# Boundary masks for the shifted feature maps: filling moved from the Pool engine to the Vector engine, with the semaphores that went with it

A Trainium2 kernel in raw Bass, reviewed for correctness before it was run.

## The reference

~~~python
import numpy as np
import jax
import jax.numpy as jnp
def _softmax(x, axis=-1):
    return jax.nn.softmax(x, axis=axis)
def _gelu(x):
    return jax.nn.gelu(x, approximate=True)
def _silu(x):
    return jax.nn.silu(x)
def _sigmoid(x):
    return jax.nn.sigmoid(x)
def _layernorm(x, axis=-1, eps=1e-05):
    m = jnp.mean(x, axis=axis, keepdims=True)
    v = jnp.var(x, axis=axis, keepdims=True)
    return (x - m) / jnp.sqrt(v + eps)
def _scatter_add(tgt, idx, src, axis=0):
    return tgt.at[idx].add(src)
def _segment_sum(src, seg, n):
    return jax.ops.segment_sum(src, seg, n)
kernel_name = 'mk_conv_preact_d1_conv_nchw128_r4_0f927a'
def setup_inputs(seed: int=0):
    np.random.seed(seed)
    _w = jnp.asarray
    def _rec_inputs():
        import jax
        import jax.numpy as jnp
        _gk = jax.random.key(seed)
        x = -0.0003929 + 0.9999 * jax.random.normal(jax.random.fold_in(_gk, 1), (2, 32, 64, 64), jnp.float32)
        return x
    x = _rec_inputs()
    def _L0_conv_setup():
        import jax, jax.numpy as jnp
        import numpy as np
        from jax import lax
        BN_EPS = 0.001
        BN_S = float(1.0 / np.sqrt(1.0 + BN_EPS))
        DN = ('NCHW', 'OIHW', 'NCHW')
        def conv3(x, w, stride):
            return lax.conv_general_dilated(x, w, (stride, stride), [(1, 1), (1, 1)], dimension_numbers=DN)
        def conv1x1(x, w, stride):
            return lax.conv_general_dilated(x, w, (stride, stride), [(0, 0), (0, 0)], dimension_numbers=DN)
        def deconv2(x, w):
            n, c, h, wd = x.shape
            y = jnp.einsum('nchw,cokl->nohkwl', x, w)
            return y.reshape(n, w.shape[1], 2 * h, 2 * wd)
        def basic_block(x, w1, w2, stride=1, ds=None):
            out = jax.nn.relu(conv3(x, w1, stride) * BN_S)
            out = conv3(out, w2, 1) * BN_S
            identity = conv1x1(x, ds, stride) * BN_S if ds is not None else x
            return jax.nn.relu(out + identity)
        key = jax.random.key(seed)
        ks = jax.random.split(key, 18)
        D = 32
        w33 = lambda k: jax.random.normal(k, (D, D, 3, 3), jnp.float32) * 0.04
        w11 = lambda k: jax.random.normal(k, (D, D, 1, 1), jnp.float32) * 0.12
        wT = lambda k: jax.random.normal(k, (D, D, 2, 2), jnp.float32) * 0.06
        return {'x': jax.random.normal(ks[0], (2, D, 64, 64), jnp.float32), 'e0b0c1': w33(ks[1]), 'e0b0c2': w33(ks[2]), 'e0b1c1': w33(ks[3]), 'e0b1c2': w33(ks[4]), 'e1b0c1': w33(ks[5]), 'e1b0c2': w33(ks[6]), 'e1b0ds': w11(ks[7]), 'e1b1c1': w33(ks[8]), 'e1b1c2': w33(ks[9]), 'e2b0c1': w33(ks[10]), 'e2b0c2': w33(ks[11]), 'e2b0ds': w11(ks[12]), 'e2b1c1': w33(ks[13]), 'e2b1c2': w33(ks[14]), 'dec0w': wT(ks[15]), 'dec1w': wT(ks[16])}
    _L0_conv_all = _L0_conv_setup()
    _L0_conv_in = {k: v for k, v in _L0_conv_all.items() if k in ('e0b0c1', 'e0b0c2', 'e0b1c1', 'e0b1c2', 'e1b0c1', 'e1b0c2', 'e1b0ds', 'e1b1c1', 'e1b1c2', 'e2b0c1', 'e2b0c2', 'e2b0ds', 'e2b1c1', 'e2b1c2', 'dec0w', 'dec1w')}
    del _L0_conv_all
    return {'x': x, 'L0_conv_e0b0c1': _L0_conv_in['e0b0c1'], 'L0_conv_e0b0c2': _L0_conv_in['e0b0c2'], 'L0_conv_e0b1c1': _L0_conv_in['e0b1c1'], 'L0_conv_e0b1c2': _L0_conv_in['e0b1c2'], 'L0_conv_e1b0c1': _L0_conv_in['e1b0c1'], 'L0_conv_e1b0c2': _L0_conv_in['e1b0c2'], 'L0_conv_e1b0ds': _L0_conv_in['e1b0ds'], 'L0_conv_e1b1c1': _L0_conv_in['e1b1c1'], 'L0_conv_e1b1c2': _L0_conv_in['e1b1c2'], 'L0_conv_e2b0c1': _L0_conv_in['e2b0c1'], 'L0_conv_e2b0c2': _L0_conv_in['e2b0c2'], 'L0_conv_e2b0ds': _L0_conv_in['e2b0ds'], 'L0_conv_e2b1c1': _L0_conv_in['e2b1c1'], 'L0_conv_e2b1c2': _L0_conv_in['e2b1c2'], 'L0_conv_dec0w': _L0_conv_in['dec0w'], 'L0_conv_dec1w': _L0_conv_in['dec1w']}
def reference(x, L0_conv_e0b0c1, L0_conv_e0b0c2, L0_conv_e0b1c1, L0_conv_e0b1c2, L0_conv_e1b0c1, L0_conv_e1b0c2, L0_conv_e1b0ds, L0_conv_e1b1c1, L0_conv_e1b1c2, L0_conv_e2b0c1, L0_conv_e2b0c2, L0_conv_e2b0ds, L0_conv_e2b1c1, L0_conv_e2b1c2, L0_conv_dec0w, L0_conv_dec1w):
    import jax
    import jax.numpy as jnp
    def _L0_conv_ref(x, e0b0c1, e0b0c2, e0b1c1, e0b1c2, e1b0c1, e1b0c2, e1b0ds, e1b1c1, e1b1c2, e2b0c1, e2b0c2, e2b0ds, e2b1c1, e2b1c2, dec0w, dec1w):
        import jax, jax.numpy as jnp
        import numpy as np
        from jax import lax
        BN_EPS = 0.001
        BN_S = float(1.0 / np.sqrt(1.0 + BN_EPS))
        DN = ('NCHW', 'OIHW', 'NCHW')
        def conv3(x, w, stride):
            return lax.conv_general_dilated(x, w, (stride, stride), [(1, 1), (1, 1)], dimension_numbers=DN)
        def conv1x1(x, w, stride):
            return lax.conv_general_dilated(x, w, (stride, stride), [(0, 0), (0, 0)], dimension_numbers=DN)
        def deconv2(x, w):
            n, c, h, wd = x.shape
            y = jnp.einsum('nchw,cokl->nohkwl', x, w)
            return y.reshape(n, w.shape[1], 2 * h, 2 * wd)
        def basic_block(x, w1, w2, stride=1, ds=None):
            out = jax.nn.relu(conv3(x, w1, stride) * BN_S)
            out = conv3(out, w2, 1) * BN_S
            identity = conv1x1(x, ds, stride) * BN_S if ds is not None else x
            return jax.nn.relu(out + identity)
        x = basic_block(x, e0b0c1, e0b0c2)
        x = basic_block(x, e0b1c1, e0b1c2)
        f0 = x
        x = basic_block(x, e1b0c1, e1b0c2, stride=2, ds=e1b0ds)
        x = basic_block(x, e1b1c1, e1b1c2)
        f1 = x
        x = basic_block(x, e2b0c1, e2b0c2, stride=2, ds=e2b0ds)
        x = basic_block(x, e2b1c1, e2b1c2)
        x = (jax.nn.relu(deconv2(x, dec0w) * BN_S) + f1) * BN_S
        x = (jax.nn.relu(deconv2(x, dec1w) * BN_S) + f0) * BN_S
        return x
    def _gn(v, G=32, eps=1e-05):
        B_, C_, H_, W_ = v.shape
        g = v.reshape(B_, G, C_ // G, H_, W_)
        m = jnp.mean(g, axis=(2, 3, 4), keepdims=True)
        s = jnp.var(g, axis=(2, 3, 4), keepdims=True)
        return ((g - m) / jnp.sqrt(s + eps)).reshape(v.shape)
    def _ln_c(v, eps=1e-06):
        m = jnp.mean(v, axis=1, keepdims=True)
        s = jnp.var(v, axis=1, keepdims=True)
        return (v - m) / jnp.sqrt(s + eps)
    def _ln_t(v, eps=1e-05):
        m = jnp.mean(v, axis=-1, keepdims=True)
        s = jnp.var(v, axis=-1, keepdims=True)
        return (v - m) / jnp.sqrt(s + eps)
    def _to_tokens(v):
        B_, C_, H_, W_ = v.shape
        return v.reshape(B_, C_, H_ * W_).transpose(0, 2, 1)
    def _from_tokens(t, like):
        B_, C_, H_, W_ = like.shape
        return t.transpose(0, 2, 1).reshape(B_, C_, H_, W_)
    x = x + _L0_conv_ref(_gn(x), L0_conv_e0b0c1, L0_conv_e0b0c2, L0_conv_e0b1c1, L0_conv_e0b1c2, L0_conv_e1b0c1, L0_conv_e1b0c2, L0_conv_e1b0ds, L0_conv_e1b1c1, L0_conv_e1b1c2, L0_conv_e2b0c1, L0_conv_e2b0c2, L0_conv_e2b0ds, L0_conv_e2b1c1, L0_conv_e2b1c2, L0_conv_dec0w, L0_conv_dec1w)
    return x
_drawn_inputs = setup_inputs
def setup_inputs(seed=0):
    import zlib
    import numpy as np
    out = dict(_drawn_inputs(seed))
    spreads = {}
    factors = {'L0_conv_e1b0c1': 3.184,
     'L0_conv_e1b0c2': 2.812,
     'L0_conv_e1b1c1': 4.951,
     'L0_conv_e1b1c2': 4.057,
     'L0_conv_e2b0c1': 8.0,
     'L0_conv_e2b0c2': 8.0,
     'L0_conv_e2b0ds': 8.0,
     'L0_conv_e2b1c1': 8.0,
     'L0_conv_e2b1c2': 8.0,
     'L0_conv_dec0w': 7.486}
    for name, (base, spread) in spreads.items():
        noise = np.random.default_rng([zlib.crc32(name.encode()), seed]).standard_normal(out[name].shape)
        drawn = base * np.exp(spread * noise) if base else spread * noise
        out[name] = jnp.asarray(drawn.astype(out[name].dtype))
    for name, factor in factors.items():
        out[name] = (out[name] * factor).astype(out[name].dtype)
    return out
~~~

## The kernel before

This version failed with a data race:

~~~text
RaceCondition: Serialization hazard (Pool instruction with Q7 core 0 writing SBUF partitions 64-79 then Pool instruction with Q7 core 4 writing SBUF partitions 64-79): the earlier instruction is Pool instruction #21 and engine Pool is only synchronized with Pool instructions through #19 when the current instruction issues; two Q7 cores both reading, or both writing, the same 16 SBUF partitions at the same time can corrupt data and hang the Pool engine (seen on trn2 hardware). Make the Pool engine wait for the earlier instruction's completion before it issues the current one.
Earlier instruction:
I-113 :  PL Memset out=[dt.float32@inside0_set+72896:[[1122, 64], [1, 34]]] mode=Const constant=0 
Current instruction:
I-114 :  PL Memset out=[dt.float32@inside0_set+33:[[1122, 128], [34, 33]]] mode=Const constant=0 
~~~

~~~python
from contextlib import ExitStack
import concourse.bass as bass
from concourse import mybir
F32 = mybir.dt.float32
F32R = mybir.dt.float32r
ACT = mybir.ActivationFunctionType
ALU = mybir.AluOpType
IMAGES, CH, SIDE = 2, 32, 64
P = 4 * CH
BLOCKS = [SIDE // 2, SIDE // 4, SIDE // 8]
FRONT = [2, 2, 1]
EVEN_ROWS = [f + b + 1 for f, b in zip(FRONT, BLOCKS)]
EVEN_COLS = [38, 22, 12]
ODD_ROWS = [b + 1 for b in BLOCKS]
ODD_COLS = [b + 2 for b in BLOCKS]
BN_SCALE = float(1.0 / (1.0 + 0.001) ** 0.5)
GN_EPS = 1e-5
BANK = 512
BANKS = 8
STATS = 6
RAW_SLOTS = 4
RELU_SLOTS = 4
WEIGHTS = [
    ("e0b0c1", 4, BN_SCALE), ("e0b0c2", 4, BN_SCALE), ("e0b1c1", 4, BN_SCALE), ("e0b1c2", 4, BN_SCALE),
    ("e1b0c1", 9, BN_SCALE), ("e1b0c2", 4, BN_SCALE), ("e1b0ds", 4, BN_SCALE),
    ("e1b1c1", 4, BN_SCALE), ("e1b1c2", 4, BN_SCALE),
    ("e2b0c1", 9, BN_SCALE), ("e2b0c2", 4, BN_SCALE), ("e2b0ds", 4, BN_SCALE),
    ("e2b1c1", 4, BN_SCALE), ("e2b1c2", 4, BN_SCALE),
    ("dec0w", 4, BN_SCALE), ("dec1w", 4, BN_SCALE ** 3),
]
W_INDEX = {name: k for k, (name, _, _) in enumerate(WEIGHTS)}
class Stage:
    def __init__(self, name, kind, level, rows, residual=None, shortcut=None):
        self.name, self.kind, self.level, self.rows = name, kind, level, rows
        self.residual, self.shortcut = residual, shortcut
        if kind == "dec1":
            self.total = 2
            return
        self.total = ODD_ROWS[level] if kind in ("odd", "down") else BLOCKS[level]
STAGES = [
    Stage("e0b0c1", "odd", 0, 11),
    Stage("e0b0c2", "even", 0, 16, residual="normed"),
    Stage("e0b1c1", "odd", 0, 11),
    Stage("e0b1c2", "even", 0, 16, residual="block0"),
    Stage("e1b0c1", "down", 1, 17),
    Stage("e1b0c2", "even", 1, 16, shortcut="e1b0ds"),
    Stage("e1b1c1", "odd", 1, 17),
    Stage("e1b1c2", "even", 1, 16, shortcut="identity"),
    Stage("e2b0c1", "down", 2, 9),
    Stage("e2b0c2", "even", 2, 8, shortcut="e2b0ds"),
    Stage("e2b1c1", "odd", 2, 9),
    Stage("e2b1c2", "even", 2, 8, shortcut="identity"),
    Stage("dec0w", "dec0", 1, 16),
    Stage("dec1w", "dec1", 0, 1),
]
class Piece:
    def __init__(self, stage, index, image, row, rows):
        self.stage, self.index, self.image, self.row, self.rows = stage, index, image, row, rows
def cut_pieces():
    pieces = []
    for s, stage in enumerate(STAGES):
        for image in range(IMAGES):
            for row in range(0, stage.total, stage.rows):
                pieces.append(Piece(s, len(pieces), image, row, min(stage.rows, stage.total - row)))
    return pieces
PIECES = cut_pieces()
MAPPED = [p for p in PIECES if STAGES[p.stage].kind != "dec1"]
NORM_ROWS = 16
NORM_PIECES = BLOCKS[0] // NORM_ROWS
def produced(stage, image, last_row):
    done = [p.index for p in PIECES if p.stage == stage and p.image == image and p.row <= last_row]
    return max(done) + 1
def last_row_read(piece):
    stage = STAGES[piece.stage]
    end = piece.row + piece.rows - 1
    if stage.kind == "odd":
        return min(end, BLOCKS[stage.level] - 1)
    if stage.kind == "down":
        return min(2 * end, BLOCKS[stage.level - 1] - 1)
    if stage.kind == "even":
        return end + 1
    return BLOCKS[2] - 1 if stage.kind == "dec0" else BLOCKS[1] - 1
def build(nc, x, consts, weights, out):
    ctx = ExitStack()
    with ctx:
        def sb(name, shape, dt=F32):
            return ctx.enter_context(nc.sbuf_tensor(name, shape, dt))
        def sem(name):
            return ctx.enter_context(nc.semaphore(name))
        x_sb = sb("x_sb", [P, IMAGES, 32, 32])
        normed = sb("normed", [P, IMAGES, 32, 32])
        block0 = sb("block0", [P, IMAGES, 32, 32])
        skip0 = sb("skip0", [P, IMAGES, 32, 32])
        skip1 = sb("skip1", [P, IMAGES, 4, 8, 8])
        result = sb("result", [P, IMAGES, 4, 16, 16])
        even = [sb(f"even{v}", [P, 2, IMAGES, EVEN_ROWS[v], EVEN_COLS[v]], F32R) for v in range(3)]
        odd = [sb(f"odd{v}", [P, 2, IMAGES, ODD_ROWS[v], ODD_COLS[v]], F32R) for v in range(3)]
        up = sb("up", [P, 2, IMAGES, 16, 16], F32R)
        inside = [sb(f"inside{v}", [P, ODD_ROWS[v], ODD_COLS[v]]) for v in range(3)]
        relu = sb("relu", [P, RELU_SLOTS, BANK])
        raw = sb("raw", [P, RAW_SLOTS, 9, P])
        w_sb = [sb(f"w_{n}", [P, 2, m, P], F32R) for n, m, _ in WEIGHTS]
        const_sb = sb("const_sb", [P, 2 * P + 4])
        same_channel = const_sb[:, 0:P]
        eye = const_sb[:, P:2 * P]
        quad_mask = const_sb[:, 2 * P:2 * P + 4]
        eye_r = sb("eye_r", [P, P], F32R)
        stats = sb("stats", [P, IMAGES, NORM_PIECES, STATS])
        spread = sb("spread", [P, IMAGES, 4, NORM_PIECES * STATS])
        all_stats = sb("all_stats", [P, IMAGES, 4 * NORM_PIECES * STATS])
        moments = sb("moments", [P, IMAGES, 2])
        scratch = sb("scratch", [P, IMAGES, 8])
        psum = ctx.enter_context(nc.psum_tensor("psum", [P, BANKS, BANK], F32))
        const_loaded = sem("const_loaded")
        x_loaded = [[sem(f"x_loaded{i}_{h}") for h in range(NORM_PIECES)] for i in range(IMAGES)]
        w_loaded = [sem(f"w_loaded_{n}") for n, _, _ in WEIGHTS]
        zeros_set = sem("zeros_set")
        inside_ones = sem("inside_ones")
        inside_set = sem("inside_set")
        eye_ready = sem("eye_ready")
        norm_step = sem("norm_step")
        stats_spread = sem("stats_spread")
        stats_summed = sem("stats_summed")
        variance = sem("variance")
        deviation = sem("deviation")
        norm_ready = sem("norm_ready")
        norm_hi = sem("norm_hi")
        norm_lo = sem("norm_lo")
        w_hi = sem("w_hi")
        w_lo = sem("w_lo")
        summed = sem("summed")
        relu_ready = sem("relu_ready")
        hi_ready = sem("hi_ready")
        lo_ready = sem("lo_ready")
        skip1_ready = sem("skip1_ready")
        skip0_scaled = sem("skip0_scaled")
        skip0_ready = sem("skip0_ready")
        stored = sem("stored")
        def even_inside(level, half, image, row, rows):
            f, b = FRONT[level], BLOCKS[level]
            return even[level][:, half, image, f + row:f + row + rows, f:f + b]
        def bank_of(piece):
            return psum[:, piece.index % BANKS, :]
        def rows_of(flat, piece):
            stage = STAGES[piece.stage]
            cols = ODD_COLS[stage.level] if stage.kind in ("odd", "down") else BLOCKS[stage.level]
            return flat[:, 0:piece.rows * cols].rearrange("p (r c) -> p r c", c=cols)
        def quadrant_of(piece, j):
            return bank_of(piece)[:, 256 * j:256 * j + 256].rearrange("p (a b) -> p a b", a=16)
        def fp32_of(piece):
            stage = STAGES[piece.stage]
            if stage.residual is not None:
                return block0[:, piece.image, piece.row:piece.row + piece.rows, :]
            return rows_of(relu[:, piece.index % RELU_SLOTS, :], piece)
        def split_of(piece, half):
            stage = STAGES[piece.stage]
            if stage.kind in ("odd", "down"):
                return odd[stage.level][:, half, piece.image, piece.row:piece.row + piece.rows, :]
            return even_inside(stage.level, half, piece.image, piece.row, piece.rows)
        def dec0_parts(piece, half):
            flat = relu[:, piece.index % RELU_SLOTS, 0:256].rearrange("p (i j a b) -> p i a j b", i=2, j=2, a=8)
            home = up[:, half, piece.image, :, :].rearrange("p (a i) (b j) -> p i a j b", i=2, j=2)
            return [(flat[:, i], home[:, i]) for i in range(2)]
        block = ctx.enter_context(nc.Block())
        @block.sync
        def _(sp):
            def load_x(image):
                for h in range(NORM_PIECES):
                    rows = slice(h * NORM_ROWS, (h + 1) * NORM_ROWS)
                    sp.dma_start(x_sb[:, image, rows, :], x[:, image, rows, :]).then_inc(x_loaded[image][h], 16)
            load_x(0)
            sp.dma_start(const_sb[:], consts[:]).then_inc(const_loaded, 16)
            for k, (name, products, _) in enumerate(WEIGHTS):
                if k >= RAW_SLOTS:
                    sp.wait_ge(w_lo, k - RAW_SLOTS + 1)
                sp.dma_start(raw[:, k % RAW_SLOTS, 0:products, :], weights[k][:]).then_inc(w_loaded[k], 16)
                if k == 0:
                    load_x(1)
            for piece in PIECES[len(MAPPED):]:
                sp.wait_ge(relu_ready, piece.index + 1)
                quads = slice(2 * piece.row, 2 * piece.row + 2)
                sp.dma_start(out[:, piece.image, quads], result[:, piece.image, quads]).then_inc(stored, 16)
            sp.wait_ge(stored, 16 * (len(PIECES) - len(MAPPED)))
        @block.gpsimd
        def _(pool):
            for v in range(3):
                f, b = FRONT[v], BLOCKS[v]
                maps = even[v][:].bitcast(F32).rearrange("p h i r c -> p (h i) r c")
                pool.memset(maps[:, :, 0:f, :], 0.0)
                pool.memset(maps[:, :, f + b:, :], 0.0)
                pool.memset(maps[:, :, f:f + b, 0:f], 0.0)
                pool.memset(maps[:, :, f:f + b, f + b:], 0.0).then_inc(zeros_set, 1)
            for v in range(3):
                pool.memset(inside[v][:], 1.0).then_inc(inside_ones, 1)
            for v in range(3):
                b = BLOCKS[v]
                pool.wait_ge(inside_ones, 3)
                pool.memset(inside[v][0:64, 0, :], 0.0)
                pool.memset(inside[v][64:128, b, :], 0.0)
                pool.memset(inside[v][:, :, b + 1:], 0.0)
                for i in range(2):
                    pool.memset(inside[v][64 * i:64 * i + 32, :, 0:1], 0.0)
                    last = pool.memset(inside[v][64 * i + 32:64 * i + 64, :, b:b + 1], 0.0)
                last.then_inc(inside_set, 1)
            for n in range(IMAGES * NORM_PIECES):
                image, row = n // NORM_PIECES, n % NORM_PIECES * NORM_ROWS
                pool.wait_ge(norm_hi, n + 1)
                pool.tensor_tensor(even_inside(0, 1, image, row, NORM_ROWS),
                                   normed[:, image, row:row + NORM_ROWS, :],
                                   even_inside(0, 0, image, row, NORM_ROWS).bitcast(F32),
                                   ALU.subtract).then_inc(norm_lo, 1)
            for piece in MAPPED:
                stage = STAGES[piece.stage]
                pool.wait_ge(hi_ready, piece.index + 1)
                if stage.kind == "dec0":
                    parts = [dec0_parts(piece, h) for h in range(2)]
                    for (flat, hi), (_, lo) in zip(*parts):
                        last = pool.tensor_tensor(lo, flat, hi.bitcast(F32), ALU.subtract)
                    last.then_inc(lo_ready, 1)
                elif stage.residual is not None:
                    spare = rows_of(relu[:, piece.index % RELU_SLOTS, :], piece)
                    pool.tensor_scalar(spare, fp32_of(piece), 0.0, None, ALU.max).then_inc(zeros_set, 1)
                    pool.wait_ge(zeros_set, 3 + sum(STAGES[q.stage].residual is not None
                                                    for q in PIECES[:piece.index + 1]))
                    pool.tensor_tensor(split_of(piece, 1), spare, split_of(piece, 0).bitcast(F32),
                                       ALU.subtract).then_inc(lo_ready, 1)
                else:
                    pool.tensor_tensor(split_of(piece, 1), fp32_of(piece), split_of(piece, 0).bitcast(F32),
                                       ALU.subtract).then_inc(lo_ready, 1)
                if stage.name == "e1b0c1":
                    pool.wait_ge(skip0_scaled, piece.image + 1)
                    pool.tensor_tensor(skip0[:, piece.image], skip0[:, piece.image], x_sb[:, piece.image],
                                       ALU.add).then_inc(skip0_ready, 1)
                if stage.name == "e1b1c2":
                    pool.wait_ge(lo_ready, piece.index + 1)
                    hi = even_inside(1, 0, piece.image, 0, 16).bitcast(F32)
                    lo = even_inside(1, 1, piece.image, 0, 16).bitcast(F32)
                    for q in range(4):
                        i, j = q // 2, q % 2
                        last = pool.tensor_tensor(skip1[:, piece.image, q], hi[:, i::2, j::2], lo[:, i::2, j::2],
                                                  ALU.add)
                    last.then_inc(skip1_ready, 1)
        @block.scalar
        def _(act):
            def weights_hi(k):
                _, products, scale = WEIGHTS[k]
                act.wait_ge(w_loaded[k], 16)
                act.activation(w_sb[k][:, 0], raw[:, k % RAW_SLOTS, 0:products, :], ACT.Copy,
                               scale=scale).then_inc(w_hi, 1)
            act.wait_ge(const_loaded, 16)
            act.activation(eye_r[:], eye, ACT.Copy).then_inc(eye_ready, 1)
            for image in range(IMAGES):
                act.wait_ge(variance, image + 1)
                act.activation(scratch[:, image, 1:2], scratch[:, image, 0:1], ACT.Sqrt).then_inc(deviation, 1)
                if image == 0:
                    weights_hi(0)
                for h in range(NORM_PIECES):
                    row = h * NORM_ROWS
                    act.wait_ge(norm_ready, image * NORM_PIECES + h + 1)
                    if image == 0 and h == 0:
                        act.wait_ge(zeros_set, 3)
                    act.activation(even_inside(0, 0, image, row, NORM_ROWS),
                                   normed[:, image, row:row + NORM_ROWS, :], ACT.Copy).then_inc(norm_hi, 1)
            for piece in MAPPED:
                stage = STAGES[piece.stage]
                act.wait_ge(relu_ready, piece.index + 1)
                if stage.kind == "dec0":
                    for flat, hi in dec0_parts(piece, 0):
                        last = act.activation(hi, flat, ACT.Copy)
                    last.then_inc(hi_ready, 1)
                else:
                    act.activation(split_of(piece, 0), fp32_of(piece), ACT.Relu).then_inc(hi_ready, 1)
                if piece.index + 1 < len(WEIGHTS):
                    weights_hi(piece.index + 1)
                if stage.name == "e1b0c1":
                    act.activation(skip0[:, piece.image], block0[:, piece.image], ACT.Relu,
                                   scale=BN_SCALE).then_inc(skip0_scaled, 1)
        @block.vector
        def _(dve):
            steps = [0]
            def step(instruction):
                steps[0] += 1
                instruction.then_inc(norm_step, 1)
                dve.wait_ge(norm_step, steps[0])
            def weights_lo(k):
                _, products, scale = WEIGHTS[k]
                dve.wait_ge(w_hi, k + 1)
                dve.scalar_tensor_tensor(out=w_sb[k][:, 1], in0=raw[:, k % RAW_SLOTS, 0:products, :], scalar=scale,
                                         in1=w_sb[k][:, 0].bitcast(F32), op0=ALU.mult,
                                         op1=ALU.subtract).then_inc(w_lo, 1)
            def norm(image):
                for h in range(NORM_PIECES):
                    rows = slice(h * NORM_ROWS, (h + 1) * NORM_ROWS)
                    dve.wait_ge(x_loaded[image][h], 16)
                    last = dve.bn_stats(stats[:, image, h, :], x_sb[:, image, rows, :])
                step(last)
                if image == 0:
                    dve.wait_ge(const_loaded, 16)
                values = NORM_PIECES * STATS
                dve.tensor_tensor(spread[:, image],
                                  stats[:, image].rearrange("p h s -> p (h s)").unsqueeze(1)
                                  .to_broadcast([P, 4, values]),
                                  quad_mask.unsqueeze(2).to_broadcast([P, 4, values]),
                                  ALU.mult).then_inc(stats_spread, 1)
                dve.wait_ge(stats_summed, image + 1)
                step(dve.tensor_copy(all_stats[:, image], psum[:, BANKS - 1, 0:4 * values]))
                step(dve.bn_aggr(moments[:, image], all_stats[:, image]))
                s = scratch[:, image]
                dve.tensor_scalar(s[:, 0:1], moments[:, image, 1:2], GN_EPS, None, ALU.add).then_inc(variance, 1)
                dve.wait_ge(deviation, image + 1)
                step(dve.reciprocal(s[:, 2:3], s[:, 1:2]))
                step(dve.tensor_tensor(s[:, 3:4], s[:, 2:3], s[:, 2:3], ALU.mult))
                step(dve.tensor_tensor(s[:, 4:5], s[:, 3:4], s[:, 0:1], ALU.mult))
                step(dve.tensor_scalar(s[:, 5:6], s[:, 4:5], -0.5, 1.5, ALU.mult, ALU.add))
                step(dve.tensor_tensor(s[:, 6:7], s[:, 5:6], s[:, 2:3], ALU.mult))
                for h in range(NORM_PIECES):
                    rows = slice(h * NORM_ROWS, (h + 1) * NORM_ROWS)
                    dve.tensor_scalar(normed[:, image, rows, :], x_sb[:, image, rows, :], moments[:, image, 0:1],
                                      s[:, 6:7], ALU.subtract, ALU.mult).then_inc(norm_ready, 1)
            norm(0)
            weights_lo(0)
            norm(1)
            dve.wait_ge(inside_set, 3)
            for piece in PIECES:
                stage = STAGES[piece.stage]
                image, rows = piece.image, slice(piece.row, piece.row + piece.rows)
                dve.wait_ge(summed, piece.index + 1)
                if stage.kind == "dec1":
                    if piece.index == len(MAPPED):
                        dve.wait_ge(skip0_ready, IMAGES)
                    for j in range(2):
                        last = dve.scalar_tensor_tensor(
                            out=result[:, image, 2 * piece.row + j], in0=quadrant_of(piece, j), scalar=0.0,
                            in1=skip0[:, image, piece.row::2, j::2], op0=ALU.max, op1=ALU.add)
                    last.then_inc(relu_ready, 1)
                    continue
                sums = rows_of(bank_of(piece), piece)
                if stage.residual is None and piece.index >= RELU_SLOTS:
                    dve.wait_ge(lo_ready, piece.index - RELU_SLOTS + 1)
                if stage.kind in ("odd", "down"):
                    last = dve.scalar_tensor_tensor(out=fp32_of(piece), in0=sums, scalar=0.0,
                                                    in1=inside[stage.level][:, rows, :],
                                                    op0=ALU.max, op1=ALU.mult)
                elif stage.residual == "normed":
                    last = dve.tensor_tensor(fp32_of(piece), normed[:, image, rows, :], sums, ALU.add)
                elif stage.residual == "block0":
                    last = dve.scalar_tensor_tensor(out=fp32_of(piece), in0=block0[:, image, rows, :], scalar=0.0,
                                                    in1=sums, op0=ALU.max, op1=ALU.add)
                elif stage.kind == "even":
                    last = dve.tensor_scalar(fp32_of(piece), sums, 0.0, None, ALU.max)
                elif stage.kind == "dec0":
                    dve.wait_ge(skip1_ready, image + 1)
                    last = dve.scalar_tensor_tensor(out=relu[:, piece.index % RELU_SLOTS, 0:256],
                                                    in0=bank_of(piece)[:, 0:256], scalar=0.0,
                                                    in1=skip1[:, image].rearrange("p q a b -> p (q a b)"),
                                                    op0=ALU.max, op1=ALU.add)
                last.then_inc(relu_ready, 1)
                if piece.index + 1 < len(WEIGHTS):
                    weights_lo(piece.index + 1)
        @block.tensor
        def _(pe):
            def products(target, terms, first=True, final=True):
                for n, (w, moving) in enumerate(terms):
                    last = pe.matmul(target, w, moving, start=(first and n == 0),
                                     stop=(final and n == len(terms) - 1))
                return last
            def wait_source(piece, ready, norm_done):
                if piece.stage == 0:
                    last = min(last_row_read(piece), BLOCKS[0] - 1)
                    pe.wait_ge(norm_done, piece.image * NORM_PIECES + last // NORM_ROWS + 1)
                else:
                    pe.wait_ge(ready, produced(piece.stage - 1, piece.image, last_row_read(piece)))
            pe.wait_ge(const_loaded, 16)
            for image in range(IMAGES):
                pe.wait_ge(stats_spread, image + 1)
                if image == 1:
                    pe.wait_ge(variance, 1)
                pe.matmul(psum[:, BANKS - 1, 0:4 * NORM_PIECES * STATS], same_channel,
                          spread[:, image].rearrange("p q s -> p (q s)"),
                          start=True, stop=True).then_inc(stats_summed, 1)
            pe.wait_ge(eye_ready, 1)
            pe.wait_ge(zeros_set, 3)
            for piece in PIECES:
                stage = STAGES[piece.stage]
                w = w_sb[W_INDEX[stage.name]]
                image, level = piece.image, stage.level
                pe.wait_ge(w_lo, W_INDEX[stage.name] + 1)
                if piece.index >= BANKS:
                    pe.wait_ge(relu_ready, piece.index - BANKS + 1)
                if stage.kind == "dec0":
                    wait_source(piece, lo_ready, norm_lo)
                    for q in range(4):
                        moving = [even_inside(2, half, image, 0, 8) for half in range(2)]
                        last = products(bank_of(piece)[:, 64 * q:64 * q + 64].rearrange("p (a b) -> p a b", a=8),
                                        [(w[:, 0, q], moving[0]), (w[:, 1, q], moving[0]), (w[:, 0, q], moving[1])])
                    last.then_inc(summed, 1)
                    continue
                if stage.kind == "dec1":
                    wait_source(piece, lo_ready, norm_lo)
                    for j in range(2):
                        q = 2 * piece.row + j
                        moving = [up[:, half, image] for half in range(2)]
                        last = products(quadrant_of(piece, j),
                                        [(w[:, 0, q], moving[0]), (w[:, 1, q], moving[0]), (w[:, 0, q], moving[1])])
                    last.then_inc(summed, 1)
                    continue
                target = rows_of(bank_of(piece), piece)
                started = False
                if stage.shortcut == "identity":
                    products(target, [(eye_r[:], even_inside(level, half, image, piece.row, piece.rows))
                                      for half in range(2)], final=False)
                    started = True
                elif stage.shortcut is not None:
                    pe.wait_ge(w_lo, W_INDEX[stage.shortcut] + 1)
                    ds, f, b = w_sb[W_INDEX[stage.shortcut]], FRONT[level - 1], BLOCKS[level - 1]
                    terms = []
                    for q in range(4):
                        i, j = q // 2, q % 2
                        moving = [even[level - 1][:, half, image, f + i:f + b:2, f + j:f + b:2] for half in range(2)]
                        terms += [(ds[:, 0, q], moving[0]), (ds[:, 1, q], moving[0]), (ds[:, 0, q], moving[1])]
                    products(target, terms, final=False)
                    started = True
                if stage.kind == "even":
                    source, origin, stride, shifts, cols = odd[level], 0, 1, 2, BLOCKS[level]
                elif stage.kind == "odd":
                    source, origin, stride, shifts, cols = even[level], FRONT[level] - 1, 1, 2, ODD_COLS[level]
                else:
                    source, origin, stride, shifts, cols = even[level - 1], FRONT[level - 1] - 2, 2, 3, ODD_COLS[level]
                def moving(half, s):
                    r = origin + stride * piece.row + s // shifts
                    c = origin + s % shifts
                    return source[:, half, image, r:r + stride * (piece.rows - 1) + 1:stride,
                                  c:c + stride * (cols - 1) + 1:stride]
                wait_source(piece, hi_ready, norm_hi)
                products(target, [(w[:, part, s], moving(0, s)) for part in range(2) for s in range(shifts ** 2)],
                         first=not started, final=False)
                wait_source(piece, lo_ready, norm_lo)
                products(target, [(w[:, 0, s], moving(1, s)) for s in range(shifts ** 2)],
                         first=False).then_inc(summed, 1)
def blocks_of(image_map):
    n, c, h, w = image_map.shape
    return image_map.reshape(n, c, h // 2, 2, w // 2, 2).transpose(3, 5, 1, 0, 2, 4).reshape(4 * c, n, h // 2, w // 2)
def conv_blocks(w, stride):
    import numpy as np
    shifts = stride + 1
    packed = np.zeros((2, 2, w.shape[1], shifts, shifts, 2, 2, w.shape[0]), w.dtype)
    for i, s, o in np.ndindex(2, shifts, 2):
        dy = 2 * s + i - stride * o - (stride - 1)
        for j, t, p in np.ndindex(2, shifts, 2):
            dx = 2 * t + j - stride * p - (stride - 1)
            if 0 <= dy < 3 and 0 <= dx < 3:
                packed[i, j, :, s, t, o, p, :] = w[:, :, dy, dx].T
    return packed.reshape(4 * w.shape[1], shifts * shifts, 4 * w.shape[0])
def shortcut_blocks(w):
    import numpy as np
    packed = np.zeros((4, w.shape[1], 4, 4, w.shape[0]), w.dtype)
    for q in range(4):
        packed[0, :, q, q, :] = w[:, :, 0, 0].T
    return packed.reshape(4 * w.shape[1], 4, 4 * w.shape[0])
def deconv_blocks(w):
    import numpy as np
    packed = np.zeros((4, w.shape[0], 4, 4 * w.shape[1]), w.dtype)
    for q in range(4):
        packed[q, :, q, :] = w.transpose(0, 2, 3, 1).reshape(w.shape[0], -1)
    return packed.reshape(4 * w.shape[0], 4, 4 * w.shape[1])
def kernel(**inputs):
    import numpy as np
    import concourse.bacc as bacc
    from concourse.bass_utils import run_bass_kernel_spmd
    arrays = {"x_in": np.ascontiguousarray(blocks_of(np.asarray(inputs["x"])))}
    part = np.arange(P)
    consts = np.zeros((P, 2 * P + 4), np.float32)
    consts[:, 0:P] = part[:, None] % CH == part[None, :] % CH
    consts[:, P:2 * P] = part[:, None] == part[None, :]
    consts[:, 2 * P:] = part[:, None] // CH == np.arange(4)[None, :]
    arrays["consts_in"] = consts
    for name, _, _ in WEIGHTS:
        w = np.asarray(inputs["L0_conv_" + name])
        if name.startswith("dec"):
            packed = deconv_blocks(w)
        elif name.endswith("ds"):
            packed = shortcut_blocks(w)
        else:
            packed = conv_blocks(w, 2 if name in ("e1b0c1", "e2b0c1") else 1)
        arrays[name + "_in"] = np.ascontiguousarray(packed)
    nc = bacc.Bacc("TRN2", target_bir_lowering=False, num_devices=1)
    ap = {n: nc.dram_tensor(n, a.shape, F32, kind="ExternalInput").ap() for n, a in arrays.items()}
    out = nc.dram_tensor("out", (P, IMAGES, 4, 16, 16), F32, kind="ExternalOutput").ap()
    build(nc, ap["x_in"], ap["consts_in"], [ap[n + "_in"] for n, _, _ in WEIGHTS], out)
    got = run_bass_kernel_spmd(nc, [arrays], core_ids=[0]).results[0]["out"]
    got = got.reshape(2, 2, CH, IMAGES, 2, 2, 16, 16)
    return np.ascontiguousarray(got.transpose(3, 2, 6, 4, 0, 7, 5, 1).reshape(IMAGES, CH, SIDE, SIDE))
~~~

## The change

The `inside` masks zero the block positions of the shifted maps that fall outside the image. Filling them takes writes that start at partitions 0, 32, 64 and 96, and on Pool those put different Q7 cores on the same partitions. The change fills the masks on the Vector engine before the normalization, where they are also read. Two `step` calls replace `inside_ones` and `inside_set`: one between the ones and the zeros, one after the zeros.

~~~diff
--- before.py
+++ after.py
@@ -114,10 +114,8 @@
         const_loaded = sem("const_loaded")
         x_loaded = [[sem(f"x_loaded{i}_{h}") for h in range(NORM_PIECES)] for i in range(IMAGES)]
         w_loaded = [sem(f"w_loaded_{n}") for n, _, _ in WEIGHTS]
         zeros_set = sem("zeros_set")
-        inside_ones = sem("inside_ones")
-        inside_set = sem("inside_set")
         eye_ready = sem("eye_ready")
         norm_step = sem("norm_step")
         stats_spread = sem("stats_spread")
         stats_summed = sem("stats_summed")
@@ -189,20 +187,8 @@
                 pool.memset(maps[:, :, 0:f, :], 0.0)
                 pool.memset(maps[:, :, f + b:, :], 0.0)
                 pool.memset(maps[:, :, f:f + b, 0:f], 0.0)
                 pool.memset(maps[:, :, f:f + b, f + b:], 0.0).then_inc(zeros_set, 1)
-            for v in range(3):
-                pool.memset(inside[v][:], 1.0).then_inc(inside_ones, 1)
-            for v in range(3):
-                b = BLOCKS[v]
-                pool.wait_ge(inside_ones, 3)
-                pool.memset(inside[v][0:64, 0, :], 0.0)
-                pool.memset(inside[v][64:128, b, :], 0.0)
-                pool.memset(inside[v][:, :, b + 1:], 0.0)
-                for i in range(2):
-                    pool.memset(inside[v][64 * i:64 * i + 32, :, 0:1], 0.0)
-                    last = pool.memset(inside[v][64 * i + 32:64 * i + 64, :, b:b + 1], 0.0)
-                last.then_inc(inside_set, 1)
             for n in range(IMAGES * NORM_PIECES):
                 image, row = n // NORM_PIECES, n % NORM_PIECES * NORM_ROWS
                 pool.wait_ge(norm_hi, n + 1)
                 pool.tensor_tensor(even_inside(0, 1, image, row, NORM_ROWS),
@@ -316,12 +302,23 @@
                 for h in range(NORM_PIECES):
                     rows = slice(h * NORM_ROWS, (h + 1) * NORM_ROWS)
                     dve.tensor_scalar(normed[:, image, rows, :], x_sb[:, image, rows, :], moments[:, image, 0:1],
                                       s[:, 6:7], ALU.subtract, ALU.mult).then_inc(norm_ready, 1)
+            for v in range(3):
+                last = dve.memset(inside[v][:], 1.0)
+            step(last)
+            for v in range(3):
+                b = BLOCKS[v]
+                dve.memset(inside[v][0:64, 0, :], 0.0)
+                dve.memset(inside[v][64:128, b, :], 0.0)
+                dve.memset(inside[v][:, :, b + 1:], 0.0)
+                for i in range(2):
+                    dve.memset(inside[v][64 * i:64 * i + 32, :, 0:1], 0.0)
+                    last = dve.memset(inside[v][64 * i + 32:64 * i + 64, :, b:b + 1], 0.0)
+            step(last)
             norm(0)
             weights_lo(0)
             norm(1)
-            dve.wait_ge(inside_set, 3)
             for piece in PIECES:
                 stage = STAGES[piece.stage]
                 image, rows = piece.image, slice(piece.row, piece.row + piece.rows)
                 dve.wait_ge(summed, piece.index + 1)
~~~

## The check

The check is the build for the chip, then a run in the instruction-level simulator with its race detector on. The run must end, and the outputs must be finite and agree with the reference within bounds. The ways it can end:

A. it passes
B. a data race: two accesses to the same memory (SBUF, PSUM or DRAM) that nothing orders, a PSUM bank conflict among them
C. a semaphore race: a wait that different increments can meet, or an increment or clear that is not ordered with a wait and can change what the wait sees
D. deadlock or hang: instructions wait on each other for ever, whether the build finds the cycle, the simulator stops, or the run times out
E. NaN or inf turns up in an output or on the way
F. wrong values: finite, but they differ from the reference by more than the check allows
G. a read of memory that was never written or still holds another tile's data, or an access out of bounds
H. the build refuses the kernel: no space, an operand or instruction that the hardware rules do not allow, or a check of the builder such as low-precision accumulation
I. the chip stops the program with an error

## The review, before the run

**Least trusted place: the zero memsets on DVE.**
- `step(last)` after the three ones waits for `norm_step` 1, and DVE runs in order, so all three fills have landed before any zero is written.
- The seven zero memsets of each level then run with no wait between them, and they overlap. For level 0, `inside[v][0:64, 0, :]` and `inside[v][:, :, b + 1:]` both write row 0, column 33 of partitions 0–63. The column memsets cross the row memsets in the same way.
- These are write-after-write pairs on one in-order engine, all writing 0.0. The measured same-engine DVE hazard is a read after a write, as the Trainium skill's VectorE page describes, and no read occurs here before the second `step`.
- The old Pool code had the same overlaps, but its report named the crossing of Q7 cores 0 and 4. That is mild evidence that plain same-engine overlap is accepted. A detector that demands a wait for it would stop here.

**Pool.** Every remaining Pool instruction starts at partition 0 and covers 128 partitions, so core k always serves its own 16. The reported hazard cannot recur. The border memsets of `even` are disjoint and cover the whole frame.

**`norm_step` count.** The mask code uses steps 1 and 2, and `norm` continues from 3. `steps[0]` is shared, and each increment is waited for before the next. No wait on `inside_ones` or `inside_set` remains.

**Mask reads.** The only reader is DVE's `in1=inside[stage.level][:, rows, :]`, after the second `step`. Partition = 64·o + 32·p + channel, so row 0 is cleared for o=0, row b for o=1, column 0 for p=0 and column b for p=1. The padding columns are cleared as well.

**Later code that the earlier stop may have hidden:**
- Pieces 0–37 are mapped and 38–41 are `dec1`. PE reuses a bank after `relu_ready >= index-7`, which is DVE finishing piece index-8.
- Bank 7 also holds the statistics. Image 1's matmul waits for `variance` 1, after the step'd copy. Piece 7 follows `hi_ready >= 3`, which lies after `norm(1)` on DVE.
- `relu` slots: DVE waits `lo_ready >= index-3`, so ACT and Pool have finished piece index-4. For residual pieces Pool writes `spare` after `hi_ready`. Its own read of that slot four pieces earlier may not be semaphore-ordered (piece 6 against piece 2).
- `zeros_set` is incremented only by Pool: 3 border signals, then one per residual piece. The `3 + sum(...)` wait includes the current piece.
- `raw` slots: load k waits `w_lo >= k-3`, which implies both readers of weight k-4 are done. All 16 weights are prepared by piece 14, and no wait cycle appears.
- `even` and `odd` are overwritten only after `summed` of a later stage, so PE's earlier reads are complete. Shortcut reads follow `lo_ready` waits that PE passed in the previous stage.
- `skip0` and `skip1` are guarded by `skip0_scaled`, `skip0_ready` and `skip1_ready`.

**Bounds and initialisation.** The largest level-0 reads are row 34 of 35 and column 36 of 38 (`down`). At level 1 they are row 18 of 19 and column 20 of 22. PSUM reads stay within written columns. SBUF use is about 212,250 bytes of roughly 212,992 per partition, unchanged by the edit.

**DVE operand rules.** Memsets start at 0, 32, 64 or 96. Each DVE instruction has at most one PSUM tensor input. All two-input instructions start at partition 0, so the quadrant-mismatch hang does not apply.

**Numerics.** Tap formulas `dy = 2*s + i - stride*o - (stride-1)` match the even, odd and stride-2 grids. Three-term hi/lo products limit F32R rounding error. `BN_SCALE ** 3` on `dec1w` together with the scaled `skip0` reproduces both decoder scalings. The Newton step refines the ScalarE square root.

Chances: A 0.64, B 0.25, C 0.02, D 0.02, E 0.01, F 0.03, G 0.01, H 0.01, I 0.01.

Forecast: A

## The result

The version failed with a data race.

~~~text
RaceCondition: Single-core race (core 0)
WRITE(inside0) without proper synchronization with prior op WRITE(inside0) which is DVE instruction #4, but this WRITE is only synchronized with DVE instructions through #3.
Prior Instruction I-359 : DVE Memset wait:S[norm_step]>=1 out=[dt.float32@inside0_set:[[1122, 64], [1, 34]]] mode=Const constant=0 
Current Instruction I-361 : DVE Memset out=[dt.float32@inside0_set+33:[[1122, 128], [34, 33]]] mode=Const constant=0 
~~~

## The repair

A later version passed the same check. Against the failing version:

~~~diff
--- before.py
+++ after.py
@@ -130,6 +130,7 @@
         relu_ready = sem("relu_ready")
         hi_ready = sem("hi_ready")
         lo_ready = sem("lo_ready")
+        lo_kept = sem("lo_kept")
         skip1_ready = sem("skip1_ready")
         skip0_scaled = sem("skip0_scaled")
         skip0_ready = sem("skip0_ready")
@@ -137,6 +138,10 @@
         def even_inside(level, half, image, row, rows):
             f, b = FRONT[level], BLOCKS[level]
             return even[level][:, half, image, f + row:f + row + rows, f:f + b]
+        def wait_lo(engine, index):
+            kept = STAGES[PIECES[index].stage].residual is not None
+            engine.wait_ge(lo_kept if kept else lo_ready,
+                           sum((STAGES[p.stage].residual is not None) == kept for p in PIECES[:index + 1]))
         def bank_of(piece):
             return psum[:, piece.index % BANKS, :]
         def rows_of(flat, piece):
@@ -203,14 +208,7 @@
                     for (flat, hi), (_, lo) in zip(*parts):
                         last = pool.tensor_tensor(lo, flat, hi.bitcast(F32), ALU.subtract)
                     last.then_inc(lo_ready, 1)
-                elif stage.residual is not None:
-                    spare = rows_of(relu[:, piece.index % RELU_SLOTS, :], piece)
-                    pool.tensor_scalar(spare, fp32_of(piece), 0.0, None, ALU.max).then_inc(zeros_set, 1)
-                    pool.wait_ge(zeros_set, 3 + sum(STAGES[q.stage].residual is not None
-                                                    for q in PIECES[:piece.index + 1]))
-                    pool.tensor_tensor(split_of(piece, 1), spare, split_of(piece, 0).bitcast(F32),
-                                       ALU.subtract).then_inc(lo_ready, 1)
-                else:
+                elif stage.residual is None:
                     pool.tensor_tensor(split_of(piece, 1), fp32_of(piece), split_of(piece, 0).bitcast(F32),
                                        ALU.subtract).then_inc(lo_ready, 1)
                 if stage.name == "e1b0c1":
@@ -218,7 +216,7 @@
                     pool.tensor_tensor(skip0[:, piece.image], skip0[:, piece.image], x_sb[:, piece.image],
                                        ALU.add).then_inc(skip0_ready, 1)
                 if stage.name == "e1b1c2":
-                    pool.wait_ge(lo_ready, piece.index + 1)
+                    wait_lo(pool, piece.index)
                     hi = even_inside(1, 0, piece.image, 0, 16).bitcast(F32)
                     lo = even_inside(1, 1, piece.image, 0, 16).bitcast(F32)
                     for q in range(4):
@@ -308,12 +306,12 @@
             step(last)
             for v in range(3):
                 b = BLOCKS[v]
-                dve.memset(inside[v][0:64, 0, :], 0.0)
-                dve.memset(inside[v][64:128, b, :], 0.0)
+                dve.memset(inside[v][0:64, 0, 0:b + 1], 0.0)
+                dve.memset(inside[v][64:128, b, 0:b + 1], 0.0)
                 dve.memset(inside[v][:, :, b + 1:], 0.0)
                 for i in range(2):
-                    dve.memset(inside[v][64 * i:64 * i + 32, :, 0:1], 0.0)
-                    last = dve.memset(inside[v][64 * i + 32:64 * i + 64, :, b:b + 1], 0.0)
+                    dve.memset(inside[v][64 * i:64 * i + 32, 1 - i:b + 1 - i, 0:1], 0.0)
+                    last = dve.memset(inside[v][64 * i + 32:64 * i + 64, 1 - i:b + 1 - i, b:b + 1], 0.0)
             step(last)
             norm(0)
             weights_lo(0)
@@ -333,7 +331,7 @@
                     continue
                 sums = rows_of(bank_of(piece), piece)
                 if stage.residual is None and piece.index >= RELU_SLOTS:
-                    dve.wait_ge(lo_ready, piece.index - RELU_SLOTS + 1)
+                    wait_lo(dve, piece.index - RELU_SLOTS)
                 if stage.kind in ("odd", "down"):
                     last = dve.scalar_tensor_tensor(out=fp32_of(piece), in0=sums, scalar=0.0,
                                                     in1=inside[stage.level][:, rows, :],
@@ -352,8 +350,13 @@
                                                     in1=skip1[:, image].rearrange("p q a b -> p (q a b)"),
                                                     op0=ALU.max, op1=ALU.add)
                 last.then_inc(relu_ready, 1)
-                if piece.index + 1 < len(WEIGHTS):
-                    weights_lo(piece.index + 1)
+                if 0 < piece.index < len(WEIGHTS):
+                    weights_lo(piece.index)
+                if stage.residual is not None:
+                    dve.wait_ge(hi_ready, piece.index + 1)
+                    dve.scalar_tensor_tensor(out=split_of(piece, 1), in0=fp32_of(piece), scalar=0.0,
+                                             in1=split_of(piece, 0).bitcast(F32), op0=ALU.max,
+                                             op1=ALU.subtract).then_inc(lo_kept, 1)
         @block.tensor
         def _(pe):
             def products(target, terms, first=True, final=True):
@@ -361,12 +364,14 @@
                     last = pe.matmul(target, w, moving, start=(first and n == 0),
                                      stop=(final and n == len(terms) - 1))
                 return last
-            def wait_source(piece, ready, norm_done):
+            def wait_source(piece, half):
                 if piece.stage == 0:
-                    last = min(last_row_read(piece), BLOCKS[0] - 1)
-                    pe.wait_ge(norm_done, piece.image * NORM_PIECES + last // NORM_ROWS + 1)
+                    pe.wait_ge(norm_lo if half else norm_hi,
+                               piece.image * NORM_PIECES + last_row_read(piece) // NORM_ROWS + 1)
+                elif half == 0:
+                    pe.wait_ge(hi_ready, produced(piece.stage - 1, piece.image, last_row_read(piece)))
                 else:
-                    pe.wait_ge(ready, produced(piece.stage - 1, piece.image, last_row_read(piece)))
+                    wait_lo(pe, produced(piece.stage - 1, piece.image, last_row_read(piece)) - 1)
             pe.wait_ge(const_loaded, 16)
             for image in range(IMAGES):
                 pe.wait_ge(stats_spread, image + 1)
@@ -385,7 +390,7 @@
                 if piece.index >= BANKS:
                     pe.wait_ge(relu_ready, piece.index - BANKS + 1)
                 if stage.kind == "dec0":
-                    wait_source(piece, lo_ready, norm_lo)
+                    wait_source(piece, 1)
                     for q in range(4):
                         moving = [even_inside(2, half, image, 0, 8) for half in range(2)]
                         last = products(bank_of(piece)[:, 64 * q:64 * q + 64].rearrange("p (a b) -> p a b", a=8),
@@ -393,7 +398,7 @@
                     last.then_inc(summed, 1)
                     continue
                 if stage.kind == "dec1":
-                    wait_source(piece, lo_ready, norm_lo)
+                    wait_source(piece, 1)
                     for j in range(2):
                         q = 2 * piece.row + j
                         moving = [up[:, half, image] for half in range(2)]
@@ -428,10 +433,10 @@
                     c = origin + s % shifts
                     return source[:, half, image, r:r + stride * (piece.rows - 1) + 1:stride,
                                   c:c + stride * (cols - 1) + 1:stride]
-                wait_source(piece, hi_ready, norm_hi)
+                wait_source(piece, 0)
                 products(target, [(w[:, part, s], moving(0, s)) for part in range(2) for s in range(shifts ** 2)],
                          first=not started, final=False)
-                wait_source(piece, lo_ready, norm_lo)
+                wait_source(piece, 1)
                 products(target, [(w[:, 0, s], moving(1, s)) for s in range(shifts ** 2)],
                          first=False).then_inc(summed, 1)
 def blocks_of(image_map):
~~~

## Which parts matter

Each of these was run through the same check:

- only the part of the repair at lines 133 to 133 (from `skip1_ready = sem("skip1_ready")`) of the failing version: failed with a data race, as before
- the repair without its part at lines 221 to 316 (from `pool.wait_ge(lo_ready, piece.index + 1)`) of the failing version: failed with a data race, as before
- the repair without its part at lines 336 to 356 (from `dve.wait_ge(lo_ready, piece.index - RELU_SLOTS + 1)`) of the failing version: deadlocked ("DeadlockException: Deadlock detected! / simulate(): machine quiescent with 31 timeline(s) still parked — deadlock: /   core 0 I-133: parked on SemWait { wait: SyncWait { sync_type: semaphore, id: 135, ant_name: Some("hi_ready"), wait_mode: sem_ge_imm, wait_value: Some(11), wait_reg: None }, receive_overhead_ns: 35 }")

## Why

The fault is in the zero fills of the masks, which overlap and have no wait between them:

- `dve.memset(inside[v][0:64, 0, :], 0.0)` writes row 0, columns 0 to 33, on partitions 0–63 at level 0. The message prints this as `[[1122, 64], [1, 34]]`.
- `dve.memset(inside[v][:, :, b + 1:], 0.0)` has b = 32, so it writes column 33 of all 33 rows on all 128 partitions. The message prints this as `inside0_set+33:[[1122, 128], [34, 33]]`.
- The two share row 0, column 33, on partitions 0–63.

The counts fit. The three fills with 1.0 are the first three DVE memsets, and `step(last)` waits for `norm_step` 1. That orders DVE only through #3. The first zero fill is the fourth memset, and it carries that wait (`wait:S[norm_step]>=1`). The fill between the two, on `inside[v][64:128, b, :]`, touches other partitions than #4. The column 33 fill then meets #4, whose completion nothing has awaited. Following it on DVE in program order did not count as synchronization for this detector.

Moving the fills off Pool removed the crossing of Q7 cores, but it kept the overlapping rectangles. The row fills cross the column fills in five further pairs at each level:

- row 0 with column 0 and with column b;
- row b with column 0, with column b and with the padding columns.

The detector stopped at the first pair.

**The lines that remove it.** The row fills now end at `0:b + 1`, so they no longer touch the padding columns. The column fills now take rows `1 - i:b + 1 - i`. For i = 0 that skips row 0, which the fill of partitions 0–63 covers. For i = 1 it skips row b, which the fill of partitions 64–127 covers. The fills are then pairwise disjoint and still cover the same cells. This is a cure, since no pair is left to order and the masks hold the same values.

**What the runs decide.** Without the part at lines 221 to 316, which holds these bounds, the race returned as before. So the rest of the repair does not cure it. Adding the `lo_kept` semaphore alone also left the race.

The part at lines 336 to 356 is not needed to remove this race. Without it, but with the new bounds, the run reported a deadlock and no race. In that mixture Pool no longer makes the low halves of the residual pieces, and the DVE lines that make them and raise `lo_kept` are missing.

Stage 0 makes pieces 0–5 and stage 1 makes pieces 6–9, so piece 10 opens stage 2. On PE, piece 10 reaches its low-half wait on `lo_kept`, which nothing raises, before it signals `summed`. DVE and ACT therefore never finish piece 10, and `hi_ready` cannot reach 11. That fits the printed wait, which matches Pool's wait for piece 10, although the message does not name the engine. This deadlock belongs to a half-applied repair and not to the failing version.

**What is not settled.** The part at lines 221 to 316 also changes a Pool wait on `lo_ready`, and no run separates that change from the mask bounds. The smallest repair of this race that the evidence supports is the new bounds alone (not run). A `step` between the row fills and the column fills of each level should also order the pairs (not run). Whether the rest of the repair fixes a second fault behind the first or serves another purpose is not shown.

## On a chip

Probably only the checker objects: by the code both memsets write 0.0 to the shared cells, so either order leaves the same bytes, and `step(last)` comes before any reader. No skill page or run shows harm from two VectorE memsets that write the same value.

## The review in hindsight

The review named the cause but chose another letter. It marked the zero fills as the least trusted place and gave the exact cells, row 0, column 33, partitions 0–63. It also wrote that "A detector that demands a wait for it would stop here", and then put B at 0.25.

The step that went wrong is "That is mild evidence that plain same-engine overlap is accepted." The old run printed one hazard, and its current instruction was this same column 33 memset. A run that stops on one complaint about an instruction does not show that a second complaint about it was accepted.

The old text, though its hazard was one of two Q7 cores, if anything pointed the other way. It counted what had been awaited ("only synchronized with Pool instructions through #19") and asked for a wait on completion. In the changed code, `step(last)` stands between the ones and the zeros, which is a wait for exactly this kind of same-engine overwrite. By that measure the overlapping zeros were unordered.

The review also argued that the measured hazard concerns reads after writes. That speaks to the chip and not to what the detector demands.

## What to carry to other kernels

When overlapping writes move to another engine, the overlap moves with them. Intersect the rectangles pair by pair, and either make them disjoint or put a completion wait between them. This race detector treated two overlapping writes on one DVE queue as unordered without a wait, even when both write the same constant. An earlier report names the first hazard found and does not clear other hazards of the same instructions.
